# Convolution stage of `convolved_heads`: q, k and v all computed channel-major from one split copy of the raw tile, in two rotating PSUM banks, with k and v turned by PE transposes

A Trainium2 kernel in raw Bass, reviewed for correctness before it was run.

## The reference

~~~python
import numpy as np
import jax
import jax.numpy as jnp
def _softmax(x, axis=-1):
    return jax.nn.softmax(x, axis=axis)
def _gelu(x):
    return jax.nn.gelu(x, approximate=True)
def _silu(x):
    return jax.nn.silu(x)
def _sigmoid(x):
    return jax.nn.sigmoid(x)
def _layernorm(x, axis=-1, eps=1e-05):
    m = jnp.mean(x, axis=axis, keepdims=True)
    v = jnp.var(x, axis=axis, keepdims=True)
    return (x - m) / jnp.sqrt(v + eps)
def _scatter_add(tgt, idx, src, axis=0):
    return tgt.at[idx].add(src)
def _segment_sum(src, seg, n):
    return jax.ops.segment_sum(src, seg, n)
kernel_name = 'mk_conv_preact_d2_conv_nchw512_r2_d25f9b'
def setup_inputs(seed: int=0):
    np.random.seed(seed)
    _w = jnp.asarray
    def _rec_inputs():
        import jax
        import jax.numpy as jnp
        _gk = jax.random.key(seed)
        x = -0.0001546 + 1 * jax.random.normal(jax.random.fold_in(_gk, 1), (8, 256, 64, 64), jnp.float32)
        return x
    x = _rec_inputs()
    def _L0_conv_setup():
        import jax, jax.numpy as jnp
        import numpy as np
        WS = 8
        SHIFT = 4
        HEADS = 16
        key = jax.random.key(seed)
        k1, k2, k3 = jax.random.split(key, 3)
        x = jax.random.normal(k1, (16, 256, 64, 64), dtype=jnp.float32)
        w = jax.random.normal(k2, (HEADS, WS * WS, WS * WS), dtype=jnp.float32) * 0.02
        b = jax.random.normal(k3, (HEADS, WS * WS), dtype=jnp.float32) * 0.02
        return {'x': x, 'w': w, 'b': b}
    _L0_conv_all = _L0_conv_setup()
    _L0_conv_in = {k: v for k, v in _L0_conv_all.items() if k in ('w', 'b')}
    del _L0_conv_all
    def _L1_conv_setup():
        import jax, jax.numpy as jnp
        from jax import lax
        import numpy as np
        DIM = 8
        BN_EPS = 1e-05
        ATT_EPS = 1e-15
        key = jax.random.key(seed)
        ks = jax.random.split(key, 6)
        B, C, H, W = (2, 256, 64, 64)
        total_dim = 256
        c3 = 3 * total_dim
        x = jax.random.normal(ks[0], (B, C, H, W), dtype=jnp.float32)
        w_qkv = jax.random.normal(ks[1], (c3, C), dtype=jnp.float32) * 0.02
        w_dw = jax.random.normal(ks[2], (c3, 1, 5, 5), dtype=jnp.float32) * 0.05
        w_pw = jax.random.normal(ks[3], (c3, 8, 1, 1), dtype=jnp.float32) * 0.1
        w_proj = jax.random.normal(ks[4], (256, 2 * total_dim), dtype=jnp.float32) * 0.02
        bn_gamma = jnp.ones((256,), jnp.float32)
        bn_beta = jnp.zeros((256,), jnp.float32)
        bn_mean = jnp.zeros((256,), jnp.float32)
        bn_var = jnp.ones((256,), jnp.float32)
        return {'x': x, 'w_qkv': w_qkv, 'w_dw': w_dw, 'w_pw': w_pw, 'w_proj': w_proj, 'bn_gamma': bn_gamma, 'bn_beta': bn_beta, 'bn_mean': bn_mean, 'bn_var': bn_var}
    _L1_conv_all = _L1_conv_setup()
    _L1_conv_in = {k: v for k, v in _L1_conv_all.items() if k in ('w_qkv', 'w_dw', 'w_pw', 'w_proj', 'bn_gamma', 'bn_beta', 'bn_mean', 'bn_var')}
    del _L1_conv_all
    return {'x': x, 'L0_conv_w': _L0_conv_in['w'], 'L0_conv_b': _L0_conv_in['b'], 'L1_conv_w_qkv': _L1_conv_in['w_qkv'], 'L1_conv_w_dw': _L1_conv_in['w_dw'], 'L1_conv_w_pw': _L1_conv_in['w_pw'], 'L1_conv_w_proj': _L1_conv_in['w_proj'], 'L1_conv_bn_gamma': _L1_conv_in['bn_gamma'], 'L1_conv_bn_beta': _L1_conv_in['bn_beta'], 'L1_conv_bn_mean': _L1_conv_in['bn_mean'], 'L1_conv_bn_var': _L1_conv_in['bn_var']}
def reference(x, L0_conv_w, L0_conv_b, L1_conv_w_qkv, L1_conv_w_dw, L1_conv_w_pw, L1_conv_w_proj, L1_conv_bn_gamma, L1_conv_bn_beta, L1_conv_bn_mean, L1_conv_bn_var):
    import jax
    import jax.numpy as jnp
    def _L0_conv_ref(x, w, b):
        import jax, jax.numpy as jnp
        import numpy as np
        WS = 8
        SHIFT = 4
        HEADS = 16
        ws, shift, heads = (WS, SHIFT, HEADS)
        B, C, H, W = x.shape
        hd = C // heads
        ws2 = ws * ws
        x = jnp.transpose(x, (0, 2, 3, 1))
        Pl, Pr, Pt, Pb = (ws - shift, shift, ws - shift, shift)
        x = jnp.pad(x, ((0, 0), (Pt, Pb), (Pl, Pr), (0, 0)))
        _H, _W = (H + ws, W + ws)
        nWh, nWw = (_H // ws, _W // ws)
        xw = x.reshape(B, nWh, ws, nWw, ws, C)
        xw = jnp.transpose(xw, (0, 1, 3, 2, 4, 5)).reshape(-1, ws2, heads, hd)
        xw = jnp.transpose(xw, (0, 2, 1, 3))
        y = jnp.einsum('nhjd,hij->nhid', xw, w) + b[None, :, :, None]
        y = jnp.transpose(y, (0, 2, 1, 3)).reshape(-1, ws, ws, C)
        y = y.reshape(B, nWh, nWw, ws, ws, C)
        y = jnp.transpose(y, (0, 1, 3, 2, 4, 5)).reshape(B, _H, _W, C)
        y = y[:, Pt:_H - Pb, Pl:_W - Pr, :]
        return jnp.transpose(y, (0, 3, 1, 2))
    def _L1_conv_ref(x, w_qkv, w_dw, w_pw, w_proj, bn_gamma, bn_beta, bn_mean, bn_var):
        import jax, jax.numpy as jnp
        from jax import lax
        import numpy as np
        DIM = 8
        BN_EPS = 1e-05
        ATT_EPS = 1e-15
        B, C, H, W = x.shape
        dn = ('NCHW', 'OIHW', 'NCHW')
        qkv = jnp.einsum('bchw,oc->bohw', x, w_qkv)
        y = lax.conv_general_dilated(qkv, w_dw, (1, 1), [(2, 2), (2, 2)], feature_group_count=w_dw.shape[0], dimension_numbers=dn)
        y = lax.conv_general_dilated(y, w_pw, (1, 1), [(0, 0), (0, 0)], feature_group_count=w_pw.shape[0] // w_pw.shape[1], dimension_numbers=dn)
        mqkv = jnp.concatenate([qkv, y], axis=1)
        N = H * W
        mqkv = mqkv.reshape(B, -1, 3 * DIM, N)
        q = jax.nn.relu(mqkv[:, :, :DIM])
        k = jax.nn.relu(mqkv[:, :, DIM:2 * DIM])
        v = mqkv[:, :, 2 * DIM:]
        v = jnp.pad(v, ((0, 0), (0, 0), (0, 1), (0, 0)), constant_values=1.0)
        vk = jnp.einsum('bhdn,bhen->bhde', v, k)
        out = jnp.einsum('bhde,bhen->bhdn', vk, q)
        out = out[:, :, :-1] / (out[:, :, -1:] + ATT_EPS)
        out = out.reshape(B, -1, H, W)
        out = jnp.einsum('bchw,oc->bohw', out, w_proj)
        inv = bn_gamma / jnp.sqrt(bn_var + BN_EPS)
        out = out * inv[None, :, None, None] + (bn_beta - bn_mean * inv)[None, :, None, None]
        return out
    def _gn(v, G=32, eps=1e-05):
        B_, C_, H_, W_ = v.shape
        g = v.reshape(B_, G, C_ // G, H_, W_)
        m = jnp.mean(g, axis=(2, 3, 4), keepdims=True)
        s = jnp.var(g, axis=(2, 3, 4), keepdims=True)
        return ((g - m) / jnp.sqrt(s + eps)).reshape(v.shape)
    def _ln_c(v, eps=1e-06):
        m = jnp.mean(v, axis=1, keepdims=True)
        s = jnp.var(v, axis=1, keepdims=True)
        return (v - m) / jnp.sqrt(s + eps)
    def _ln_t(v, eps=1e-05):
        m = jnp.mean(v, axis=-1, keepdims=True)
        s = jnp.var(v, axis=-1, keepdims=True)
        return (v - m) / jnp.sqrt(s + eps)
    def _to_tokens(v):
        B_, C_, H_, W_ = v.shape
        return v.reshape(B_, C_, H_ * W_).transpose(0, 2, 1)
    def _from_tokens(t, like):
        B_, C_, H_, W_ = like.shape
        return t.transpose(0, 2, 1).reshape(B_, C_, H_, W_)
    x = x + _L0_conv_ref(_gn(x), L0_conv_w, L0_conv_b)
    x = x + _L1_conv_ref(_gn(x), L1_conv_w_qkv, L1_conv_w_dw, L1_conv_w_pw, L1_conv_w_proj, L1_conv_bn_gamma, L1_conv_bn_beta, L1_conv_bn_mean, L1_conv_bn_var)
    return x
_drawn_inputs = setup_inputs
def setup_inputs(seed=0):
    import zlib
    import numpy as np
    out = dict(_drawn_inputs(seed))
    spreads = {'L1_conv_bn_gamma': (1.0, 0.6),
     'L1_conv_bn_beta': (0.0, 0.1),
     'L1_conv_bn_mean': (0.0, 0.1),
     'L1_conv_bn_var': (1.0, 0.6)}
    factors = {'L0_conv_b': 2.844,
     'L1_conv_w_qkv': 8.0,
     'L1_conv_w_dw': 8.0,
     'L1_conv_w_pw': 8.0,
     'L1_conv_w_proj': 8.0}
    for name, (base, spread) in spreads.items():
        noise = np.random.default_rng([zlib.crc32(name.encode()), seed]).standard_normal(out[name].shape)
        drawn = base * np.exp(spread * noise) if base else spread * noise
        out[name] = jnp.asarray(drawn.astype(out[name].dtype))
    for name, factor in factors.items():
        out[name] = (out[name] * factor).astype(out[name].dtype)
    return out
~~~

## The kernel before

This version passed the check below.

Parts that the change does not touch are left out, as marked.

~~~python
from contextlib import ExitStack
import concourse.bass as bass
from concourse import mybir
F32 = mybir.dt.float32
F32R = mybir.dt.float32r
ALU = mybir.AluOpType
ACT = mybir.ActivationFunctionType
AX = mybir.AxisListType
P = 128
B, C, H, W = 8, 256, 64, 64
CT = C // P
GN_CH = 8
GN_EPS = 1e-5
WS, SHIFT, MIX_HEADS = 8, 4, 16
MIX_CH = C // MIX_HEADS
WIN_ROWS = (H + WS) // WS
PAIRS = (W + WS + 15) // 16
PAD_W = PAIRS * 16
WR = 3
GROUPS = WIN_ROWS // WR
GP = WR * PAIRS
FILLS = (GP + 1) // 2
D = 8
AH = 32
HT = P // D
QT = 6
NB = 16
PBK = NB + 1
PN = PBK * PBK
NPH = 16
POS = NB * NB
TAP = 8
BN_EPS = 1e-5
ATT_EPS = 1e-15
VW = P + 1
# ... lines 36 to 58 left out
STAT_LINKS = 11
# ... lines 60 to 83 left out
NORM_CHAIN = 7
# ... lines 85 to 92 left out
def norm_tiles(sb, sem_of, tag):
    T = {n: sb(f"{tag}_{n}", [P, CT], F32) for n in
# ... lines 95 to 97 left out
def make_constants(nc, ctx, K):
    def sb(name, shape):
        return ctx.enter_context(nc.sbuf_tensor(name, shape, F32))
# ... lines 101 to 105 left out
    with ExitStack() as c2:
        done = c2.enter_context(nc.semaphore("const_done"))
# ... lines 108 to 131 left out
def window_mixing(nc, K, x_in, w_mix, b_mix, x1_dram):
    with ExitStack() as ctx:
        def sb(name, shape, dt=F32):
            return ctx.enter_context(nc.sbuf_tensor(name, shape, dt))
        def psum(name, shape):
            return ctx.enter_context(nc.psum_tensor(name, shape, F32))
        def sem(name):
            return ctx.enter_context(nc.semaphore(name))
# ... lines 140 to 166 left out
        N_T, N_M, N_K = GROUPS * FILLS, GROUPS * MIX_HEADS // 2, WIN_ROWS
# ... lines 168 to 198 left out
        def _(act):
            for f in range(MIX_HEADS // 4):
                act.wait_ge(w_turned, f + 1)
                act.activation(wT[:, 4 * f:4 * f + 4, :].rearrange("p h m -> p (h m)"), t_ps[:, f % 2, :],
                               ACT.Copy).then_inc(w_ready, 1)
            act.wait_ge(pad_zero, 1)
            norm_std(act, 0, T, ns)
            def normalise(b, par):
# ... lines 207 to 218 left out
                act.wait_ge(xn_ready, b + 1)
                act.activation(T["used"][:, 0:1], T["sc"][:, 0:1], ACT.Copy).then_inc(ns["scaled"], 1)
            def body(i, last_body):
                for par in range(2):
                    b = 2 * i + par
                    normalise(b, par)
                    for g in range(GROUPS):
                        at_least(act, m_full, N_M * b + (MIX_HEADS // 2) * (g - 1))
                        for f in range(FILLS):
# ... lines 228 to 230 left out
                            act.activation(xT[:, (g + par) % 2, 2 * f:2 * f + np_, :].rearrange("p a c -> p (a c)"),
                                           t_ps[:, n % 2, 0:np_ * C], ACT.Copy).then_inc(t_taken, 1)
                        if g == 2 and not (last_body and par == 1):
                            norm_std(act, b + 1, T, ns)
            over_image_pairs(act, body)
        @block.tensor
        def _(pe):
# ... lines 238 to 244 left out
            norm_group_sums(pe, 0, T, mv, stat_ps, K["gavg"], ns)
            def turn(b, g):
                for f in range(FILLS):
                    n = FILLS * g + f
# ... lines 249 to 268 left out
            def turn_back(b, g, par):
                pe.wait_ge(m_taken, N_M * b + (MIX_HEADS // 2) * (g + 1))
                for r in range(WR):
                    wy = WR * g + r
                    at_least(pe, k_taken, N_K * b + wy)
                    for q in range(PAIRS):
                        for ct in range(CT):
                            dst = k_ps[:, ct, P * q:P * q + P] if q < 4 else k_ps[:, 2, P * ct:P * ct + P]
                            last = pe.transpose(dst, yT[:, (g + par) % 2, PAIRS * r + q, P * ct:P * ct + P], K["ident"][:, :])
                    last.then_inc(k_full, 1)
            def body(i, last_body):
                for par in range(2):
# ... lines 281 to 295 left out
        def _(dve):
# ... lines 297 to 318 left out
            def add_bias(b, g, par):
                for hp in range(MIX_HEADS // 2):
# ... lines 321 to 327 left out
                    bb = bias[:, 2 * hp:2 * hp + 2].unsqueeze(2).unsqueeze(3).broadcast_to([P, 2, GP, MIX_CH])
                    dve.tensor_tensor(out, src, bb, ALU.add).then_inc(m_taken, 1)
            def add_rows(b, g, par):
                img = x[par][:, :, :].rearrange("p t (h w) -> p t h w", w=W)
                for r in range(WR):
# ... lines 333 to 335 left out
                    y1 = y0 + r1 - r0
                    dve.wait_ge(k_full, N_K * b + wy + 1)
                    for ct in range(CT):
                        quad = k_ps[:, ct, :].rearrange("p (q r c) -> p r q c", q=4, c=16)
# ... lines 340 to 345 left out
                        last = dve.tensor_tensor(right, right, edge[:, r0:r1, 0:SHIFT], ALU.add)
                    last.then_inc(k_taken, 1)
                return last
            def body(i, last_body):
                for par in range(2):
# ... lines 351 to 364 left out
                    add_rows(b, 2, par)
                    dve.wait_ge(k_taken, N_K * (b + 1))
                    dve.tensor_copy(T["dm"][:, 0:1], T["sc"][:, 0:1]).then_inc(x1_done, 1)
            over_image_pairs(dve, body)
def projections(nc, K, w_qkv, x1_dram, qkv_dram):
    with ExitStack() as ctx:
        def sb(name, shape, dt=F32):
            return ctx.enter_context(nc.sbuf_tensor(name, shape, dt))
        def psum(name, shape):
            return ctx.enter_context(nc.psum_tensor(name, shape, F32))
        def sem(name):
            return ctx.enter_context(nc.semaphore(name))
        NCH = 8
        TILES = (2, 4, 3, 5, 0, 1)
# ... lines 379 to 421 left out
        def _(sp):
            for t in range(QT):
                src = w_qkv.rearrange("(h k c) i -> k h c i", k=3, c=D)[t // 2, HT * (t % 2):HT * (t % 2) + HT, :, :]
                for h in range(HT):
                    sp.dma_start(w_raw[D * h:D * h + D, t, :], src[h, :, :]).then_inc(w_loaded, 16)
            own = Own(sp, w_loaded)
            def body(i, last):
                for par in range(2):
                    b = 2 * i + par
                    for n in range(NCH):
                        c = place(n)
                        p0 = 4 * ((n // 2 + 2) % 4) + 2 * ((n + 1) % 2)
                        own.wait_ge(staged, NCH * b + n + 1)
                        for t in (2, 4, 3, 5):
                            sp.dma_start(qkv_dram[P * t:P * t + P, p0:p0 + 2, b, :], stage[:, c, t, :, :])\
                                .then_inc(stored[c], 16)
                        own.wait_ge(q_ready, NCH * b + n + 1)
                        own.wait_ge(q_ready_v, NCH * b + n + 1)
                        for t in (0, 1):
                            sp.dma_start(qkv_dram[P * t:P * t + P, p0:p0 + 2, b, :], stage[:, c, t, :, :])\
# ... lines 442 to 448 left out
        def _(pool):
            pool.memset(stage[:, :, :, :, :], 0.0).then_inc(zeroed, 1)
            pool.memset(vT[:, :, :, P:VW], 1.0).then_inc(zeroed, 1)
            pool.wait_ge(zeroed, 2)
            def body(i, last_body):
# ... lines 454 to 465 left out
        def _(act):
# ... lines 467 to 471 left out
            for f in range(3):
                act.wait_ge(w_turned, f + 1)
                act.activation(wh[:, :, P * 2 * f:P * 2 * f + 2 * P], t_ps[:, f % 2, :].rearrange("p (c m) -> p c m", c=CT),
                               ACT.Copy).then_inc(w_split, 1)
                act.wait_ge(w_split, 2 * f + 2)
            norm_std(act, 0, T, ns)
            act.wait_ge(zeroed, 2)
            def split(b, n, par):
                if n == 0:
                    act.wait_ge(ns["scale"], b + 1)
# ... lines 482 to 489 left out
                if n == NCH - 1:
                    act.activation(T["used"][:, 0:1], T["nb"][:, 0:1], ACT.Copy).then_inc(ns["scaled"], 1)
                at_least(act, o_full, QT * (NCH * b + n - 1))
                act.activation(xh[:, n % 2, :, :], xn[:, n % 2, :, :], ACT.Copy).then_inc(xh_ready, 1)
            def body(i, last_body):
                for par in range(2):
                    b = 2 * i + par
                    split(b, 0, par)
                    for n in range(NCH):
# ... lines 499 to 501 left out
                        for u in range(2):
                            act.wait_ge(o_full, o0 + 2 * u + 1)
                            if u == 0:
                                at_least(act, staged, NCH * b + n - 1)
                                at_least(act, t_full, 4 * (NCH * b + n - 1))
                            act.activation(kv[:, n % 2, 2 * u, :], o_ps[:, (2 * u) % 3, :], ACT.Copy).then_inc(kv_ready, 1)
                        act.wait_ge(o_full, o0 + 5)
                        stage_free(act, b, n)
                        act.activation(inside(0, n), dense(o_ps[:, 1, :]), ACT.Copy).then_inc(q_ready, 1)
                        for u in range(2):
                            act.wait_ge(t_full, 4 * (NCH * b + n) + 2 * u + 1)
# ... lines 513 to 523 left out
        def _(pe):
            pe.wait_ge(w_loaded, 16 * QT * HT)
            for f in range(3):
                at_least(pe, w_split, 2 * (f - 1))
# ... lines 528 to 535 left out
            def product(b, n, j):
# ... lines 537 to 556 left out
                last.then_inc(o_full, 1)
            def turn(b, n, u):
                at_least(pe, k_turned, 2 * (NCH * b + n) + u)
                at_least(pe, v_turned, 2 * (NCH * b + n) + u)
# ... lines 561 to 596 left out
        def _(dve):
            chain = Chain(dve, ns["chain"])
            for f in range(3):
                dve.wait_ge(w_split, 2 * f + 1)
                hi = wh[:, :, P * 2 * f:P * 2 * f + 2 * P]
                dve.tensor_tensor(wl[:, :, P * 2 * f:P * 2 * f + 2 * P], t_ps[:, f % 2, :].rearrange("p (c m) -> p c m", c=CT),
                                  hi.bitcast(F32), ALU.subtract).then_inc(w_split, 1)
            def moments(b, par, i, ct):
                if ct == 0:
# ... lines 606 to 616 left out
            dve.wait_ge(zeroed, 2)
            def split(b, n):
                dve.wait_ge(xh_ready, NCH * b + n + 1)
                dve.tensor_tensor(xl[:, n % 2, :, :], xn[:, n % 2, :, :], xh[:, n % 2, :, :].bitcast(F32),
                                  ALU.subtract).then_inc(xl_ready, 1)
            def body(i, last_body):
                for par in range(2):
# ... lines 624 to 627 left out
                    for n in range(NCH):
                        if n + 1 < NCH:
                            split(b, n + 1)
                        if n == NCH - 1:
                            dve.wait_ge(xn_ready, NCH * (b + 1))
                            dve.tensor_copy(T["t1"][:, 0:1], K["ident"][:, 0:1]).then_inc(x_free, 1)
                        o0 = QT * (NCH * b + n)
                        for u in range(2):
# ... lines 636 to 642 left out
                        for u in range(2):
                            dve.wait_ge(t_full, 4 * (NCH * b + n) + 2 * u + 2)
                            at_least(dve, vk_full, NCH * b + n)
                            dve.tensor_copy(vT[:, u, :, 0:P], t_ps[:, 1, :].rearrange("p (a c) -> p a c", a=4))\
                                .then_inc(v_turned, 1)
                        if nxt and n in (2, 4):
                            moments(b + 1, npar, ni, 0 if n == 2 else 1)
                        if nxt and n == 6:
                            scale(b + 1)
                    dve.wait_ge(vk_full, NCH * (b + 1))
# ... lines 653 to 661 left out
def convolved_heads(nc, K, w_dw, w_pw, taps_dram, qkv_dram, att_dram):
    with ExitStack() as ctx:
        def sb(name, shape, dt=F32):
            return ctx.enter_context(nc.sbuf_tensor(name, shape, dt))
        def psum(name, shape):
            return ctx.enter_context(nc.psum_tensor(name, shape, F32))
        def sem(name):
            return ctx.enter_context(nc.semaphore(name))
        STEPS = B // 2
        TT = TAP * TAP
        ROWS = PBK * NB
        dw = sb("dw", [P, QT, 25])
        flip = sb("flip", [P, QT, 25])
        shifted = sb("shifted", [P, QT, NPH, TT])
        taps = sb("taps", [P, QT * HT, TT])
        pw_raw = sb("pw_raw", [P, QT, D])
        pw_rep = sb("pw_rep", [P, QT, NPH, D])
        pw = sb("pw", [P, QT * HT, D])
        wprod = sb("wprod", [P, 3, TT, D])
        wh = [sb(f"wh{i}", [P, 3, TT * D], F32R) for i in range(2)]
        wl = [sb(f"wl{i}", [P, 3, TT * D], F32R) for i in range(2)]
        raw = [sb(f"raw{i}", [P, 3, 2 * PN]) for i in range(2)]
        qh = [sb(f"qh{i}", [P, 2 * PN], F32R) for i in range(2)]
        ql = [sb(f"ql{i}", [P, 2 * PN], F32R) for i in range(2)]
        kvh = [sb(f"kvh{i}", [P, 4, 2, ROWS], F32R) for i in range(2)]
        kvl = [sb(f"kvl{i}", [P, 4, 2, ROWS], F32R) for i in range(2)]
        qy = sb("qy", [P, 2, 512])
        kT = sb("ykT", [P, 4, P])
        vT = sb("yvT", [P, 4, VW])
        diag = sb("diag", [P, 2, VW])
        mask1 = sb("mask1", [P, VW])
        vkr = sb("vkr", [P, 2, D])
        vkb = sb("vkb", [P, 2, P])
        ksb = sb("ksb", [P, 2, P])
        den = sb("den", [P, 512])
        rec = sb("rec", [P, 512])
        att = sb("att", [P, 2, 512])
        q_ps, k_ps, v_ps = psum("q_ps", [P, 512]), psum("k_psum", [P, 512]), psum("v_ps", [P, 512])
        vk_ps, t1_ps = psum("yvk_ps", [P, 512]), psum("t1_ps", [P, 512])
        out_ps, den_ps = psum("out_ps", [P, 512]), psum("den_ps", [P, 512])
        dw_loaded, pw_loaded, taps_out, taps_loaded = sem("dw_loaded"), sem("pw_loaded"), sem("taps_out"), sem("taps_loaded")
        init, turned, pw_ready = sem("init"), sem("pw_turned"), sem("pw_ready")
        raw_loaded = [sem(f"raw_loaded{i}") for i in range(2)]
        hi_ready, lo_ready, lo_ready_q = sem("hi_ready"), sem("lo_ready"), sem("lo_ready_q")
        w_prod, w_hi, w_lo = sem("w_prod"), sem("w_hi"), sem("w_lo")
        q_full, k_full, v_full = sem("q_full"), sem("yk_full"), sem("v_full")
        q_taken, k_taken, v_taken = sem("q_taken"), sem("yk_taken"), sem("v_taken")
        vk_full, diag_ready, t1_full, bd_ready = sem("yvk_full"), sem("diag_ready"), sem("t1_full"), sem("bd_ready")
        out_full, out_taken = sem("out_full"), sem("out_taken")
        stored = [sem(f"att_stored{i}") for i in range(2)]
        link = sem("y_chain")
        lo_div = sem("div_chain")
        qkv_v = qkv_dram.rearrange("(k h c) p b n -> k h p c (b n)", k=3, c=D)
        att_v = att_dram.rearrange("(h d) p b n -> h p d (b n)", d=D)
        block = ctx.enter_context(nc.Block())
        def steps_of(i):
            for hp in range(2):
                for j in range(STEPS):
                    yield hp, 2 * i + hp, j, 2 * STEPS * i + STEPS * hp + j
        @block.sync
        def _(sp):
            own = Own(sp, init)
            for t in range(QT):
                rows = w_dw.rearrange("(h k c) i y x -> k h c (i y x)", k=3, c=D)[t // 2, HT * (t % 2):HT * (t % 2) + HT, :, :]
                sp.dma_start(dw[:, t, :], rows).then_inc(dw_loaded, 16)
                rows = w_pw.rearrange("(h k o) c y x -> k h o (c y x)", k=3, o=D)[t // 2, HT * (t % 2):HT * (t % 2) + HT, :, :]
                sp.dma_start(pw_raw[:, t, :], rows).then_inc(pw_loaded, 16)
            sp.wait_ge(init, 3)
# ... lines 730 to 732 left out
            for p in range(NPH):
                src = taps_dram.rearrange("t (h c) p n -> p c (t h) n", c=D)[p, :, :, :]
                sp.dma_start(taps[D * p:D * p + D, :, :], src).then_inc(taps_loaded, 16)
            def store(h, j, s):
                own.wait_ge(out_taken, s + 1)
                sp.dma_start(att_v[h, :, :, 2 * POS * j:2 * POS * j + 2 * POS], att[:, j % 2, :]).then_inc(stored[j % 2], 16)
            def body(i, last):
                for hp, h, j, s in steps_of(i):
                    if not isinstance(s, int) or s >= 2:
                        own.wait_ge(hi_ready, s - 1)
                        own.wait_ge(lo_ready, s - 1)
                        own.wait_ge(lo_ready_q, s - 1)
                    for k in range(3):
                        sp.dma_start(raw[j % 2][:, k, :], qkv_v[k, h, :, :, 2 * PN * j:2 * PN * j + 2 * PN])\
                            .then_inc(raw_loaded[j % 2], 16)
                    if not isinstance(s, int) or s >= STEPS:
                        store(h - 1, j, s - STEPS)
            over_head_pairs(sp, body)
            for j in range(STEPS):
                store(AH - 1, j, STEPS * (AH - 1) + j)
            for c in range(2):
                sp.wait_ge(stored[c], 16 * STEPS * AH // 2)
        @block.gpsimd
        def _(pool):
            pool.memset(shifted[:, :, :, :], 0.0).then_inc(init, 1)
            def weights_low(h, par):
                pool.wait_ge(w_hi, h + 1)
                at_least(pool, v_full, STEPS * (h - 1))
                pool.tensor_tensor(wl[par][:, :, :], wprod[:, :, :, :].rearrange("p k a o -> p k (a o)"),
                                   wh[par][:, :, :].bitcast(F32), ALU.subtract).then_inc(w_lo, 1)
            def split_q(s, j):
                pool.wait_ge(hi_ready, s + 1)
                pool.tensor_tensor(ql[j % 2][:, :], raw[j % 2][:, 0, :], qh[j % 2][:, :].bitcast(F32), ALU.subtract)\
                    .then_inc(lo_ready_q, 1)
            weights_low(0, 0)
            split_q(0, 0)
            def body(i, last):
                for hp, h, j, s in steps_of(i):
                    end = last and hp == 1
                    if not (end and j == STEPS - 1):
                        split_q(s + 1, j + 1)
                    if j == 2 and not end:
                        weights_low(h + 1, 1 - hp)
            over_head_pairs(pool, body)
        @block.scalar
        def _(act):
            act.wait_ge(pw_loaded, 16 * QT)
            act.activation(pw_rep[:, :, :, :], pw_raw[:, :, :].unsqueeze(2).broadcast_to([P, QT, NPH, D]), ACT.Copy)\
                .then_inc(pw_ready, 1)
            act.wait_ge(turned, 1)
            act.activation(pw[:, 0:4 * HT, :].rearrange("p g o -> p (g o)"), q_ps[:, :], ACT.Copy).then_inc(pw_ready, 1)
            act.activation(pw[:, 4 * HT:6 * HT, :].rearrange("p g o -> p (g o)"), k_ps[:, 0:2 * P], ACT.Copy)\
                .then_inc(pw_ready, 1)
            def weights_high(h, par):
                act.wait_ge(w_prod, h + 1)
                at_least(act, v_full, STEPS * (h - 1))
                act.activation(wh[par][:, :, :], wprod[:, :, :, :].rearrange("p k a o -> p k (a o)"), ACT.Copy)\
                    .then_inc(w_hi, 1)
            def split(s, j, use):
                act.wait_ge(raw_loaded[j % 2], 48 * use)
                at_least(act, v_full, s - 1)
                act.activation(qh[j % 2][:, :], raw[j % 2][:, 0, :], ACT.Copy)
                grid = raw[j % 2][:, 1:3, :].rearrange("p k (b y x) -> p (k b) y x", b=2, x=PBK)
                for dx in range(2):
                    last = act.activation(kvh[j % 2][:, :, dx, :].rearrange("p a (y x) -> p a y x", x=NB),
                                          grid[:, :, :, dx:dx + NB], ACT.Copy)
                last.then_inc(hi_ready, 1)
            weights_high(0, 0)
            split(0, 0, 1)
            def body(i, last):
                for hp, h, j, s in steps_of(i):
                    end = last and hp == 1
                    if not (end and j == STEPS - 1):
                        split(s + 1, j + 1, 4 * i + 2 * hp + (j + 1) // 2 + 1)
                    act.wait_ge(q_full, s + 1)
                    act.activation(qy[:, j % 2, :], q_ps[:, :], ACT.Relu).then_inc(q_taken, 1)
                    if j == 2 and not end:
                        weights_high(h + 1, 1 - hp)
                    act.wait_ge(k_full, s + 1)
                    at_least(act, vk_full, s)
                    act.activation(kT[:, :, :].rearrange("p a c -> p (a c)"), k_ps[:, :], ACT.Relu).then_inc(k_taken, 1)
            over_head_pairs(act, body)
        @block.tensor
        def _(pe):
            pe.wait_ge(pw_ready, 1)
            for t in range(QT):
                dst = q_ps[:, P * t:P * t + P] if t < 4 else k_ps[:, P * (t - 4):P * (t - 4) + P]
                last = pe.transpose(dst, pw_rep[:, t, :, :].rearrange("p a c -> p (a c)"), K["ident"][:, :])
            last.then_inc(turned, 1)
            pe.wait_ge(pw_ready, 3)
            pe.wait_ge(init, 5)
            def conv_q(s, j, par):
                pe.wait_ge(hi_ready, s + 1)
                pe.wait_ge(lo_ready_q, s + 1)
                at_least(pe, q_taken, s)
                k = 0
                for dy in range(2):
                    for dx in range(2):
                        o = (1 - dx) * 4 * TAP * D + (1 - dy) * P
                        for w, d in ((wh, qh), (wl, qh), (wh, ql)):
                            src = d[j % 2][:, :].rearrange("p (b y x) -> p b y x", b=2, x=PBK)[:, :, dy:dy + NB, dx:dx + NB]
                            last = pe.matmul(q_ps[:, :], w[par][:, 0, o:o + P], src, start=(k == 0), stop=(k == 11))
                            k += 1
                last.then_inc(q_full, 1)
            def conv_kv(s, j, par, kind, ps, full):
                for b in range(2):
                    for half in range(2):
                        a = 2 * b + half
                        k = 0
                        for dy in range(2):
                            for dx in range(2):
                                o = (1 - dx) * 4 * TAP * D + (1 - dy) * P
                                m = (8 * half + dy) * NB
                                for w, d in ((wh, kvh), (wl, kvh), (wh, kvl)):
                                    last = pe.matmul(ps[:, P * a:P * a + P], d[j % 2][:, 2 * (kind - 1) + b, dx, m:m + P],
                                                     w[par][:, kind, o:o + P], start=(k == 0), stop=(k == 11))
                                    k += 1
                last.then_inc(full, 1)
            def sum_vk(s):
                pe.wait_ge(k_taken, s + 1)
                pe.wait_ge(v_taken, s + 1)
                at_least(pe, diag_ready, s)
                for b in range(2):
                    for half in range(2):
                        a = 2 * b + half
                        last = pe.matmul(vk_ps[:, VW * b:VW * b + VW], kT[:, a, :], vT[:, a, :],
                                         start=(half == 0), stop=(half == 1))
                last.then_inc(vk_full, 1)
            def sum_phases(s):
# ... lines 862 to 865 left out
            def attend(s, j):
                pe.wait_ge(bd_ready, s + 1)
                at_least(pe, out_taken, s)
                for ps, w in ((out_ps, vkb), (den_ps, ksb)):
                    for b in range(2):
                        last = pe.matmul(ps[:, POS * b:POS * b + POS], w[:, b, :], qy[:, j % 2, POS * b:POS * b + POS],
                                         start=True, stop=True)
                last.then_inc(out_full, 1)
            def body(i, last):
                for hp, h, j, s in steps_of(i):
                    pj = (j + 1) % 2
                    prev = not isinstance(s, int) or s >= 1
                    if j == 0:
                        pe.wait_ge(w_lo, h + 1)
                    conv_q(s, j, hp)
                    if prev:
                        sum_vk(s - 1)
                    pe.wait_ge(lo_ready, s + 1)
                    at_least(pe, k_taken, s)
                    conv_kv(s, j, hp, 1, k_ps, k_full)
                    if prev:
                        sum_phases(s - 1)
                    at_least(pe, v_taken, s)
                    conv_kv(s, j, hp, 2, v_ps, v_full)
                    if prev:
                        attend(s - 1, pj)
            over_head_pairs(pe, body)
            s = AH * STEPS - 1
            sum_vk(s)
            sum_phases(s)
            attend(s, 1)
        @block.vector
        def _(dve):
            dve.wait_ge(dw_loaded, 16 * QT)
            dve.wait_ge(init, 1)
            for k in range(25):
# ... lines 902 to 905 left out
            for p in range(NPH):
                py, px = p // 4, p % 4
                grid = shifted[:, :, p, :].rearrange("p t (d u q) -> p d t u q", d=2, q=4)
                dve.tensor_copy(grid[:, 0, :, py:py + 5, px:4], fl[:, :, :, 0:4 - px])
                last = dve.tensor_copy(grid[:, 1, :, py:py + 5, 0:px + 1], fl[:, :, :, 4 - px:5])
            last.then_inc(init, 1)
            dve.tensor_copy(mask1[:, 0:P], K["gmask"][:, :]).then_inc(init, 1)
            dve.memset(mask1[:, P:VW], 1.0)
            dve.memset(vT[:, :, P:VW], 1.0).then_inc(init, 1)
            dve.wait_ge(pw_ready, 3)
            dve.wait_ge(taps_loaded, 16 * NPH)
            dve.wait_ge(init, 5)
            chain = Chain(dve, link)
            def weights(h):
                at_least(dve, w_lo, h)
                at_least(dve, w_hi, h)
                tv = taps[:, :, :].rearrange("p (k h) n -> p k h n", k=3)[:, :, bass.ds(h, 1), :]
                pv = pw[:, :, :].rearrange("p (k h) o -> p k h o", k=3)[:, :, bass.ds(h, 1), :]
                tv = tv.rearrange("p k a n -> p k (a n)").unsqueeze(3).broadcast_to([P, 3, TT, D])
                pv = pv.broadcast_to([P, 3, TT, D])
                dve.tensor_tensor(wprod[:, :, :, :], tv, pv, ALU.mult).then_inc(w_prod, 1)
            def split(s, j):
                dve.wait_ge(hi_ready, s + 1)
                grid = raw[j % 2][:, 1:3, :].rearrange("p k (b y x) -> p (k b) y x", b=2, x=PBK)
                for dx in range(2):
                    hi = kvh[j % 2][:, :, dx, :].rearrange("p a (y x) -> p a y x", x=NB)
                    lo = kvl[j % 2][:, :, dx, :].rearrange("p a (y x) -> p a y x", x=NB)
                    last = dve.tensor_tensor(lo, grid[:, :, :, dx:dx + NB], hi.bitcast(F32), ALU.subtract)
                last.then_inc(lo_ready, 1)
            def keep_diagonal(s):
                dve.wait_ge(vk_full, s + 1)
                dve.tensor_tensor(diag[:, :, :], vk_ps[:, 0:2 * VW].rearrange("p (b n) -> p b n", b=2),
                                  mask1[:, :].unsqueeze(1).broadcast_to([P, 2, VW]), ALU.mult).then_inc(diag_ready, 1)
            def spread(s):
                dve.wait_ge(t1_full, s + 1)
                t1 = t1_ps[:, 0:2 * VW].rearrange("p (b n) -> p b n", b=2)
                chain.base, chain.n = s, 0
                chain(dve.tensor_reduce(vkr[:, :, :], t1[:, :, 0:P].rearrange("p b (a d) -> p b d a", d=D), AX.X, ALU.add))
# ... lines 944 to 949 left out
            link2 = Chain(dve, lo_div)
            def divide(s, j, stored_use):
                dve.wait_ge(out_full, s + 1)
                link2.base, link2.n = 2 * s, 0
                link2(dve.tensor_scalar(den[:, :], den_ps[:, :], ATT_EPS, None, ALU.add))
                link2(dve.reciprocal(rec[:, :], den[:, :]))
                at_least(dve, stored[j % 2], 16 * stored_use)
                dve.tensor_tensor(att[:, j % 2, :], out_ps[:, :], rec[:, :], ALU.mult).then_inc(out_taken, 1)
            weights(0)
            split(0, 0)
            def body(i, last):
                for hp, h, j, s in steps_of(i):
                    end = last and hp == 1
                    prev = not isinstance(s, int) or s >= 1
                    if prev:
                        keep_diagonal(s - 1)
                    if not (end and j == STEPS - 1):
                        split(s + 1, j + 1)
                    if prev:
                        spread(s - 1)
                    dve.wait_ge(v_full, s + 1)
                    at_least(dve, vk_full, s)
                    dve.tensor_copy(vT[:, :, 0:P], v_ps[:, :].rearrange("p (a c) -> p a c", a=4)).then_inc(v_taken, 1)
                    if j == 1 and not end:
                        weights(h + 1)
                    if prev:
                        divide(s - 1, (j - 1) % 2, 4 * i + 2 * hp + (j - 1) // 2)
            over_head_pairs(dve, body)
            s = AH * STEPS - 1
            keep_diagonal(s)
            spread(s)
            divide(s, 1, AH * STEPS // 2 - 1)
def output(nc, K, w_proj, gamma, beta, mean, var, x1_dram, qkv_dram, att_dram, out_dram):
    with ExitStack() as ctx:
        def sb(name, shape, dt=F32):
            return ctx.enter_context(nc.sbuf_tensor(name, shape, dt))
        def psum(name, shape):
            return ctx.enter_context(nc.psum_tensor(name, shape, F32))
        def sem(name):
            return ctx.enter_context(nc.semaphore(name))
        KT = 4
        CH = 4
# ... lines 992 to 1038 left out
        def _(pool):
            def body(i, last):
                for par in range(2):
# ... lines 1042 to 1045 left out
                    for hb in range(2):
                        g = 2 * b + hb
                        if isinstance(g, int) and g == 1:
                            pool.wait_ge(ready, 2 + KT)
                        if not isinstance(g, int) or g >= 2:
                            pool.wait_ge(z_full, CH * (g - 1))
# ... lines 1052 to 1058 left out
        def _(act):
            act.wait_ge(std_in, 1)
            act.activation(bn["std"][:, :], bn["ve"][:, :], ACT.Sqrt).then_inc(std_out, 1)
            for kt in range(KT):
                act.wait_ge(turned, kt + 1)
                act.activation(projT[:, kt, :], z_ps[:, 0, kt % 2, 0:C], ACT.Copy).then_inc(ready, 1)
            act.wait_ge(turned, KT + 1)
            act.activation(spread[:, :, :].rearrange("p t c -> p (t c)"), z_ps[:, 1, 0, 0:2 * P], ACT.Copy).then_inc(ready, 1)
            for n in range(2 * B):
                b, t = n // 2, n % 2
                act.wait_ge(turned, KT + 2 + 2 * n)
                act.activation(vkT[:, t, :], bc_ps[:, 0, 0:P], ACT.Copy).then_inc(ready, 1)
                act.wait_ge(turned, KT + 3 + 2 * n)
                act.activation(fold_all[:, b, t, :], bc_ps[:, 1, 0:C], ACT.Copy).then_inc(ready, 1)
            def body(i, last):
                for par in range(2):
# ... lines 1075 to 1097 left out
        def _(pe):
            for kt in range(KT):
                if kt == 0:
                    pe.wait_ge(ready, 2)
                at_least(pe, ready, 2 + kt - 1)
                for o in range(CT):
# ... lines 1104 to 1108 left out
            for n in range(2 * B):
                b, t = n // 2, n % 2
                pe.wait_ge(link_vk, n + 1)
                pe.wait_ge(ready, 2 + KT + 1 + 2 * n)
                pe.transpose(bc_ps[:, 0, 0:P], vkm[:, n % 2, :], K["ident"][:, :]).then_inc(turned, 1)
                pe.wait_ge(ready, 2 + KT + 2 + 2 * n)
                pe.matmul(bc_ps[:, 1, 0:C], vkT[:, t, :], projT[:, t, :], start=True, stop=True).then_inc(turned, 1)
            pe.wait_ge(ready, 2 + KT + 1 + 4 * B)
            def denominators(g, hb, par, b):
                pe.wait_ge(q_relu, g + 1)
# ... lines 1119 to 1170 left out
        def _(dve):
# ... lines 1172 to 1184 left out
            for o in range(CT):
                last = dve.tensor_scalar(prs[:, o, :], pr_raw[:, o, :], bn["inv"][:, o:o + 1], None, ALU.mult)
            last.then_inc(ready, 1)
            chain(dve.memset(pick[:, :, :, :], 0.0))
            heads = K["gmask"][:, :].rearrange("p (h c) -> p h c", c=D)[:, :, 0]
            for t in range(2):
                for r in range(4):
                    last = dve.tensor_copy(pick[:, t, r, HT * t:HT * t + HT], heads)
            last.then_inc(ready, 1)
            dve.wait_ge(ready, 2)
            for n in range(2 * B):
                b, t = n // 2, n % 2
# ... lines 1197 to 1232 left out
def build(nc, a, out, scratch):
    with ExitStack() as ctx:
        K = {}
# ... lines 1236 to 1241 left out
_INS = ["x", "L0_conv_w", "L0_conv_b", "L1_conv_w_qkv", "L1_conv_w_dw", "L1_conv_w_pw", "L1_conv_w_proj",
        "L1_conv_bn_gamma", "L1_conv_bn_beta", "L1_conv_bn_mean", "L1_conv_bn_var"]
def kernel(**inputs):
# ... lines 1245 to 1249 left out
    for name in _INS:
        arr = np.ascontiguousarray(inputs[name])
        arrays[f"in_{name}"] = arr
        aps[name] = nc.dram_tensor(f"in_{name}", arr.shape, mybir.dt.from_np(arr.dtype), kind="ExternalInput").ap()
    out = nc.dram_tensor("out_0", (B, C, H, W), F32, kind="ExternalOutput").ap()
    scratch = {
        "x1": nc.dram_tensor("x1_scratch", (B, C, H * W), F32, kind="Internal").ap(),
        "qkv": nc.dram_tensor("qkv_scratch", (3 * C, NPH, B, PN), F32, kind="Internal").ap(),
        "att": nc.dram_tensor("att_scratch", (C, NPH, B, POS), F32, kind="Internal").ap(),
        "taps": nc.dram_tensor("tap_scratch", (QT, P, NPH, TAP * TAP), F32, kind="Internal").ap(),
# ... lines 1260 to 1264 left out
~~~

## The change

The stage computed k and v position-major with many 128-column matmuls, which needed two x-shifted dense copies of the k and v data, split on ACT and DVE. Now all three kinds use the 512-column form that q already had: one ACT copy makes the float32r high part `dh`, one Pool subtract makes the low part `dl`, and each kind takes twelve matmuls into alternating halves of `c_ps`. ACT and DVE bring k and v out to `ky` and `vy`, PE transposes them in four blocks each, and the turned results go to `kT` and `vT` as before. This cuts the matmul count and takes the split work off DVE.

~~~diff
--- before.py
+++ after.py
@@ -668,9 +668,8 @@
         def sem(name):
             return ctx.enter_context(nc.semaphore(name))
         STEPS = B // 2
         TT = TAP * TAP
-        ROWS = PBK * NB
         dw = sb("dw", [P, QT, 25])
         flip = sb("flip", [P, QT, 25])
         shifted = sb("shifted", [P, QT, NPH, TT])
         taps = sb("taps", [P, QT * HT, TT])
@@ -680,13 +679,13 @@
         wprod = sb("wprod", [P, 3, TT, D])
         wh = [sb(f"wh{i}", [P, 3, TT * D], F32R) for i in range(2)]
         wl = [sb(f"wl{i}", [P, 3, TT * D], F32R) for i in range(2)]
         raw = [sb(f"raw{i}", [P, 3, 2 * PN]) for i in range(2)]
-        qh = [sb(f"qh{i}", [P, 2 * PN], F32R) for i in range(2)]
-        ql = [sb(f"ql{i}", [P, 2 * PN], F32R) for i in range(2)]
-        kvh = [sb(f"kvh{i}", [P, 4, 2, ROWS], F32R) for i in range(2)]
-        kvl = [sb(f"kvl{i}", [P, 4, 2, ROWS], F32R) for i in range(2)]
+        dh = [sb(f"dh{i}", [P, 3, 2 * PN], F32R) for i in range(2)]
+        dl = [sb(f"dl{i}", [P, 3, 2 * PN], F32R) for i in range(2)]
         qy = sb("qy", [P, 2, 512])
+        ky = sb("ky", [P, 512])
+        vy = sb("vy", [P, 512])
         kT = sb("ykT", [P, 4, P])
         vT = sb("yvT", [P, 4, VW])
         diag = sb("diag", [P, 2, VW])
         mask1 = sb("mask1", [P, VW])
@@ -695,18 +694,20 @@
         ksb = sb("ksb", [P, 2, P])
         den = sb("den", [P, 512])
         rec = sb("rec", [P, 512])
         att = sb("att", [P, 2, 512])
-        q_ps, k_ps, v_ps = psum("q_ps", [P, 512]), psum("k_psum", [P, 512]), psum("v_ps", [P, 512])
+        c_ps = psum("c_ps", [P, 2, 512])
+        kt_ps, vt_ps = psum("kt_ps", [P, 512]), psum("vt_ps", [P, 512])
         vk_ps, t1_ps = psum("yvk_ps", [P, 512]), psum("t1_ps", [P, 512])
         out_ps, den_ps = psum("out_ps", [P, 512]), psum("den_ps", [P, 512])
         dw_loaded, pw_loaded, taps_out, taps_loaded = sem("dw_loaded"), sem("pw_loaded"), sem("taps_out"), sem("taps_loaded")
         init, turned, pw_ready = sem("init"), sem("pw_turned"), sem("pw_ready")
         raw_loaded = [sem(f"raw_loaded{i}") for i in range(2)]
-        hi_ready, lo_ready, lo_ready_q = sem("hi_ready"), sem("lo_ready"), sem("lo_ready_q")
+        hi_ready, lo_ready = sem("hi_ready"), sem("lo_ready")
         w_prod, w_hi, w_lo = sem("w_prod"), sem("w_hi"), sem("w_lo")
-        q_full, k_full, v_full = sem("q_full"), sem("yk_full"), sem("v_full")
-        q_taken, k_taken, v_taken = sem("q_taken"), sem("yk_taken"), sem("v_taken")
+        c_full, q_out, k_out, v_out = sem("c_full"), sem("q_out"), sem("k_out"), sem("v_out")
+        kt_full, vt_full = sem("kt_full"), sem("vt_full")
+        k_taken, v_taken = sem("yk_taken"), sem("yv_taken")
         vk_full, diag_ready, t1_full, bd_ready = sem("yvk_full"), sem("diag_ready"), sem("t1_full"), sem("bd_ready")
         out_full, out_taken = sem("out_full"), sem("out_taken")
         stored = [sem(f"att_stored{i}") for i in range(2)]
         link = sem("y_chain")
@@ -740,9 +741,8 @@
                 for hp, h, j, s in steps_of(i):
                     if not isinstance(s, int) or s >= 2:
                         own.wait_ge(hi_ready, s - 1)
                         own.wait_ge(lo_ready, s - 1)
-                        own.wait_ge(lo_ready_q, s - 1)
                     for k in range(3):
                         sp.dma_start(raw[j % 2][:, k, :], qkv_v[k, h, :, :, 2 * PN * j:2 * PN * j + 2 * PN])\
                             .then_inc(raw_loaded[j % 2], 16)
                     if not isinstance(s, int) or s >= STEPS:
@@ -756,22 +756,22 @@
         def _(pool):
             pool.memset(shifted[:, :, :, :], 0.0).then_inc(init, 1)
             def weights_low(h, par):
                 pool.wait_ge(w_hi, h + 1)
-                at_least(pool, v_full, STEPS * (h - 1))
+                at_least(pool, c_full, 3 * STEPS * (h - 1))
                 pool.tensor_tensor(wl[par][:, :, :], wprod[:, :, :, :].rearrange("p k a o -> p k (a o)"),
                                    wh[par][:, :, :].bitcast(F32), ALU.subtract).then_inc(w_lo, 1)
-            def split_q(s, j):
+            def split(s, j):
                 pool.wait_ge(hi_ready, s + 1)
-                pool.tensor_tensor(ql[j % 2][:, :], raw[j % 2][:, 0, :], qh[j % 2][:, :].bitcast(F32), ALU.subtract)\
-                    .then_inc(lo_ready_q, 1)
+                pool.tensor_tensor(dl[j % 2][:, :, :], raw[j % 2][:, :, :], dh[j % 2][:, :, :].bitcast(F32), ALU.subtract)\
+                    .then_inc(lo_ready, 1)
             weights_low(0, 0)
-            split_q(0, 0)
+            split(0, 0)
             def body(i, last):
                 for hp, h, j, s in steps_of(i):
                     end = last and hp == 1
                     if not (end and j == STEPS - 1):
-                        split_q(s + 1, j + 1)
+                        split(s + 1, j + 1)
                     if j == 2 and not end:
                         weights_low(h + 1, 1 - hp)
             over_head_pairs(pool, body)
         @block.scalar
@@ -779,75 +779,71 @@
             act.wait_ge(pw_loaded, 16 * QT)
             act.activation(pw_rep[:, :, :, :], pw_raw[:, :, :].unsqueeze(2).broadcast_to([P, QT, NPH, D]), ACT.Copy)\
                 .then_inc(pw_ready, 1)
             act.wait_ge(turned, 1)
-            act.activation(pw[:, 0:4 * HT, :].rearrange("p g o -> p (g o)"), q_ps[:, :], ACT.Copy).then_inc(pw_ready, 1)
-            act.activation(pw[:, 4 * HT:6 * HT, :].rearrange("p g o -> p (g o)"), k_ps[:, 0:2 * P], ACT.Copy)\
+            act.activation(pw[:, 0:4 * HT, :].rearrange("p g o -> p (g o)"), c_ps[:, 0, :], ACT.Copy).then_inc(pw_ready, 1)
+            act.activation(pw[:, 4 * HT:6 * HT, :].rearrange("p g o -> p (g o)"), c_ps[:, 1, 0:2 * P], ACT.Copy)\
                 .then_inc(pw_ready, 1)
             def weights_high(h, par):
                 act.wait_ge(w_prod, h + 1)
-                at_least(act, v_full, STEPS * (h - 1))
+                at_least(act, c_full, 3 * STEPS * (h - 1))
                 act.activation(wh[par][:, :, :], wprod[:, :, :, :].rearrange("p k a o -> p k (a o)"), ACT.Copy)\
                     .then_inc(w_hi, 1)
             def split(s, j, use):
                 act.wait_ge(raw_loaded[j % 2], 48 * use)
-                at_least(act, v_full, s - 1)
-                act.activation(qh[j % 2][:, :], raw[j % 2][:, 0, :], ACT.Copy)
-                grid = raw[j % 2][:, 1:3, :].rearrange("p k (b y x) -> p (k b) y x", b=2, x=PBK)
-                for dx in range(2):
-                    last = act.activation(kvh[j % 2][:, :, dx, :].rearrange("p a (y x) -> p a y x", x=NB),
-                                          grid[:, :, :, dx:dx + NB], ACT.Copy)
-                last.then_inc(hi_ready, 1)
+                at_least(act, c_full, 3 * (s - 1))
+                act.activation(dh[j % 2][:, :, :], raw[j % 2][:, :, :], ACT.Copy).then_inc(hi_ready, 1)
             weights_high(0, 0)
             split(0, 0, 1)
             def body(i, last):
                 for hp, h, j, s in steps_of(i):
                     end = last and hp == 1
                     if not (end and j == STEPS - 1):
                         split(s + 1, j + 1, 4 * i + 2 * hp + (j + 1) // 2 + 1)
-                    act.wait_ge(q_full, s + 1)
-                    act.activation(qy[:, j % 2, :], q_ps[:, :], ACT.Relu).then_inc(q_taken, 1)
+                    act.wait_ge(c_full, 3 * s + 1)
+                    act.activation(qy[:, j % 2, :], c_ps[:, j % 2, :], ACT.Relu).then_inc(q_out, 1)
                     if j == 2 and not end:
                         weights_high(h + 1, 1 - hp)
-                    act.wait_ge(k_full, s + 1)
+                    act.wait_ge(c_full, 3 * s + 2)
+                    at_least(act, kt_full, s)
+                    act.activation(ky[:, :], c_ps[:, (j + 1) % 2, :], ACT.Relu).then_inc(k_out, 1)
+                    act.wait_ge(kt_full, s + 1)
                     at_least(act, vk_full, s)
-                    act.activation(kT[:, :, :].rearrange("p a c -> p (a c)"), k_ps[:, :], ACT.Relu).then_inc(k_taken, 1)
+                    act.activation(kT[:, :, :].rearrange("p a c -> p (a c)"), kt_ps[:, :], ACT.Copy).then_inc(k_taken, 1)
             over_head_pairs(act, body)
         @block.tensor
         def _(pe):
             pe.wait_ge(pw_ready, 1)
             for t in range(QT):
-                dst = q_ps[:, P * t:P * t + P] if t < 4 else k_ps[:, P * (t - 4):P * (t - 4) + P]
+                dst = c_ps[:, t // 4, P * (t % 4):P * (t % 4) + P]
                 last = pe.transpose(dst, pw_rep[:, t, :, :].rearrange("p a c -> p (a c)"), K["ident"][:, :])
             last.then_inc(turned, 1)
             pe.wait_ge(pw_ready, 3)
             pe.wait_ge(init, 5)
-            def conv_q(s, j, par):
-                pe.wait_ge(hi_ready, s + 1)
-                pe.wait_ge(lo_ready_q, s + 1)
-                at_least(pe, q_taken, s)
+            def convolve(s, j, par, kind):
+                if kind == 0:
+                    pe.wait_ge(lo_ready, s + 1)
+                if kind == 0:
+                    at_least(pe, k_out, s)
+                elif kind == 1:
+                    at_least(pe, v_out, s)
+                else:
+                    pe.wait_ge(q_out, s + 1)
                 k = 0
                 for dy in range(2):
                     for dx in range(2):
                         o = (1 - dx) * 4 * TAP * D + (1 - dy) * P
-                        for w, d in ((wh, qh), (wl, qh), (wh, ql)):
-                            src = d[j % 2][:, :].rearrange("p (b y x) -> p b y x", b=2, x=PBK)[:, :, dy:dy + NB, dx:dx + NB]
-                            last = pe.matmul(q_ps[:, :], w[par][:, 0, o:o + P], src, start=(k == 0), stop=(k == 11))
+                        for w, d in ((wh, dh), (wl, dh), (wh, dl)):
+                            src = d[j % 2][:, kind, :].rearrange("p (b y x) -> p b y x", b=2, x=PBK)[:, :, dy:dy + NB, dx:dx + NB]
+                            last = pe.matmul(c_ps[:, (j + kind) % 2, :], w[par][:, kind, o:o + P], src,
+                                             start=(k == 0), stop=(k == 11))
                             k += 1
-                last.then_inc(q_full, 1)
-            def conv_kv(s, j, par, kind, ps, full):
-                for b in range(2):
-                    for half in range(2):
-                        a = 2 * b + half
-                        k = 0
-                        for dy in range(2):
-                            for dx in range(2):
-                                o = (1 - dx) * 4 * TAP * D + (1 - dy) * P
-                                m = (8 * half + dy) * NB
-                                for w, d in ((wh, kvh), (wl, kvh), (wh, kvl)):
-                                    last = pe.matmul(ps[:, P * a:P * a + P], d[j % 2][:, 2 * (kind - 1) + b, dx, m:m + P],
-                                                     w[par][:, kind, o:o + P], start=(k == 0), stop=(k == 11))
-                                    k += 1
+                last.then_inc(c_full, 1)
+            def turn(s, src, ps, ready, taken, full):
+                pe.wait_ge(ready, s + 1)
+                at_least(pe, taken, s)
+                for a in range(4):
+                    last = pe.transpose(ps[:, P * a:P * a + P], src[:, P * a:P * a + P], K["ident"][:, :])
                 last.then_inc(full, 1)
             def sum_vk(s):
                 pe.wait_ge(k_taken, s + 1)
                 pe.wait_ge(v_taken, s + 1)
@@ -876,20 +872,19 @@
                     pj = (j + 1) % 2
                     prev = not isinstance(s, int) or s >= 1
                     if j == 0:
                         pe.wait_ge(w_lo, h + 1)
-                    conv_q(s, j, hp)
+                    convolve(s, j, hp, 0)
                     if prev:
                         sum_vk(s - 1)
-                    pe.wait_ge(lo_ready, s + 1)
-                    at_least(pe, k_taken, s)
-                    conv_kv(s, j, hp, 1, k_ps, k_full)
+                    convolve(s, j, hp, 1)
                     if prev:
                         sum_phases(s - 1)
-                    at_least(pe, v_taken, s)
-                    conv_kv(s, j, hp, 2, v_ps, v_full)
+                    convolve(s, j, hp, 2)
+                    turn(s, ky, kt_ps, k_out, k_taken, kt_full)
                     if prev:
                         attend(s - 1, pj)
+                    turn(s, vy, vt_ps, v_out, v_taken, vt_full)
             over_head_pairs(pe, body)
             s = AH * STEPS - 1
             sum_vk(s)
             sum_phases(s)
@@ -923,16 +918,8 @@
                 pv = pw[:, :, :].rearrange("p (k h) o -> p k h o", k=3)[:, :, bass.ds(h, 1), :]
                 tv = tv.rearrange("p k a n -> p k (a n)").unsqueeze(3).broadcast_to([P, 3, TT, D])
                 pv = pv.broadcast_to([P, 3, TT, D])
                 dve.tensor_tensor(wprod[:, :, :, :], tv, pv, ALU.mult).then_inc(w_prod, 1)
-            def split(s, j):
-                dve.wait_ge(hi_ready, s + 1)
-                grid = raw[j % 2][:, 1:3, :].rearrange("p k (b y x) -> p (k b) y x", b=2, x=PBK)
-                for dx in range(2):
-                    hi = kvh[j % 2][:, :, dx, :].rearrange("p a (y x) -> p a y x", x=NB)
-                    lo = kvl[j % 2][:, :, dx, :].rearrange("p a (y x) -> p a y x", x=NB)
-                    last = dve.tensor_tensor(lo, grid[:, :, :, dx:dx + NB], hi.bitcast(F32), ALU.subtract)
-                last.then_inc(lo_ready, 1)
             def keep_diagonal(s):
                 dve.wait_ge(vk_full, s + 1)
                 dve.tensor_tensor(diag[:, :, :], vk_ps[:, 0:2 * VW].rearrange("p (b n) -> p b n", b=2),
                                   mask1[:, :].unsqueeze(1).broadcast_to([P, 2, VW]), ALU.mult).then_inc(diag_ready, 1)
@@ -955,22 +942,21 @@
                 link2(dve.reciprocal(rec[:, :], den[:, :]))
                 at_least(dve, stored[j % 2], 16 * stored_use)
                 dve.tensor_tensor(att[:, j % 2, :], out_ps[:, :], rec[:, :], ALU.mult).then_inc(out_taken, 1)
             weights(0)
-            split(0, 0)
             def body(i, last):
                 for hp, h, j, s in steps_of(i):
                     end = last and hp == 1
                     prev = not isinstance(s, int) or s >= 1
                     if prev:
                         keep_diagonal(s - 1)
-                    if not (end and j == STEPS - 1):
-                        split(s + 1, j + 1)
-                    if prev:
                         spread(s - 1)
-                    dve.wait_ge(v_full, s + 1)
+                    dve.wait_ge(c_full, 3 * s + 3)
+                    at_least(dve, vt_full, s)
+                    dve.tensor_copy(vy[:, :], c_ps[:, j % 2, :]).then_inc(v_out, 1)
+                    dve.wait_ge(vt_full, s + 1)
                     at_least(dve, vk_full, s)
-                    dve.tensor_copy(vT[:, :, 0:P], v_ps[:, :].rearrange("p (a c) -> p a c", a=4)).then_inc(v_taken, 1)
+                    dve.tensor_copy(vT[:, :, 0:P], vt_ps[:, :].rearrange("p (a c) -> p a c", a=4)).then_inc(v_taken, 1)
                     if j == 1 and not end:
                         weights(h + 1)
                     if prev:
                         divide(s - 1, (j - 1) % 2, 4 * i + 2 * hp + (j - 1) // 2)
~~~

## The check

The check is the build for the chip, then a run in the instruction-level simulator with its race detector on. The run must end, and the outputs must be finite and agree with the reference within bounds. The ways it can end:

A. it passes
B. a data race: two accesses to the same memory (SBUF, PSUM or DRAM) that nothing orders, a PSUM bank conflict among them
C. a semaphore race: a wait that different increments can meet, or an increment or clear that is not ordered with a wait and can change what the wait sees
D. deadlock or hang: instructions wait on each other for ever, whether the build finds the cycle, the simulator stops, or the run times out
E. NaN or inf turns up in an output or on the way
F. wrong values: finite, but they differ from the reference by more than the check allows
G. a read of memory that was never written or still holds another tile's data, or an access out of bounds
H. the build refuses the kernel: no space, an operand or instruction that the hardware rules do not allow, or a check of the builder such as low-precision accumulation
I. the chip stops the program with an error

## The review, before the run

**`c_ps` rotation (least trusted).** Convolution n = 3s+kind writes bank `(j + kind) % 2`. STEPS is 4, so j has the parity of s and the bank is n % 2, also where j wraps from 3 to 0. Each convolution must therefore wait for the reader of n−2:
- Kind 0 follows k of step s−1: `at_least(pe, k_out, s)`.
- Kind 1 follows v of step s−1: `at_least(pe, v_out, s)`.
- Kind 2 follows q of the same step: `pe.wait_ge(q_out, s + 1)`.

All three are exact. The readers use `j % 2` for q, `(j + 1) % 2` for k and `j % 2` for v, after `c_full` 3s+1, 3s+2 and 3s+3. PE is the only incrementer of `c_full`. No two engines touch one bank unordered. The set-up transposes also use `c_ps`, and `pe.wait_ge(pw_ready, 3)` covers both ACT reads.

**PSUM space.** `c_ps` takes 2 banks, `kt_ps`/`vt_ps` 2, `vk_ps`/`t1_ps` 2 and `out_ps`/`den_ps` 2. That is exactly the 8 banks the Trainium skill's "PSUM — Partial Sum Buffer" page gives. The other phases allocate in their own ExitStacks.

**Split buffers.**
- ACT overwrites `dh` for step s+1 after `c_full` ≥ 3s, when the last user (step s−1) is finished.
- Pool's `dl` write waits for `hi_ready` ≥ s+2 and inherits that order.
- PE drops its `hi_ready` wait, but `lo_ready` implies it through Pool. The weights already rely on the same chain, with `wh` covered by `w_lo`.
- `raw` is reloaded for step s after `hi_ready` and `lo_ready` reach s−1. Pool's one subtract now covers q, k and v, so dropping `lo_ready_q` loses nothing.

**Weights.** The wait `3 * STEPS * (h - 1)` on `c_full`, called with h+1, means 12h convolutions: all of heads 0 to h−1. That frees the `wh`/`wl` slot.

**Transposes.**
- `ky` is rewritten after `kt_full` ≥ s, and `vy` after `vt_full` ≥ s.
- `kt_ps` and `vt_ps` are rewritten after `k_taken` and `v_taken` ≥ s.
- `kT` and `vT` are rewritten after `vk_full` ≥ s.
- `qy[j % 2]` was last read by `attend(s-2)`, which precedes conv 0 of step s on PE.
- `attend(s-1)` no longer has a `q_taken` wait before it, but kind 2 of step s−1 waited for `q_out` ≥ s.

**Deadlock, one trip.**
- PE conv 0 needs `lo_ready` s+1 and `k_out` s, both from trip s−1. `sum_vk(s-1)` needs `k_taken` and `v_taken` s, fed by both turns of trip s−1.
- DVE `keep_diagonal` then feeds `sum_phases`, and `spread` feeds `attend`.
- Kind 2 needs ACT's q copy, which needs only `c_full` 3s+1 after its split.
- The k turn needs ACT's k copy, which needs `c_full` 3s+2. At j = 2 it also needs `w_prod` h+2, issued by DVE at j = 1.
- The v turn needs `v_out` s+1, which needs `c_full` 3s+3 and `spread(s-1)`, fed by the earlier `sum_phases`. `attend(s-1)`, which stands before that turn, needs only `bd_ready` s and `out_taken` s−1.
- `divide(s-1)` needs the store of s−3. SP issues it on trip s+1 after needing `hi_ready` and `lo_ready` s, and `out_taken` s−2 from the earlier `divide(s-3)`.

There is no cycle. The tail finds `k_taken` and `v_taken` at 128. `end` skips the last split on both ACT and Pool.

**Layout.** Old block a = 2b+half held positions 128a to 128a+127 as (y, x). The new columns are b·256+16y+x, so block a of the transpose is the same set. The weight slice `o:o+P` is unchanged. ReLU before the transpose commutes. v has no ReLU, and its ones column is still set at start.

**Shapes, space, numerics.** The windowed moving operand is the one q already used, shifted by an even 578 elements. Stationary weights as float32r also had a q precedent. SBUF falls: `dh`+`dl`+`ky`+`vy` is 31,840 bytes per partition against 44,064. One more semaphore is used, and the largest `c_full` is 384. The three-term products are unchanged, and the added turns are fp32 transposes of the kind already used. The full [P, 512] output is one accumulation group per bank.

**Remaining doubt.** `sum_phases` and part of `spread` are not shown, but their PE and DVE order is the same as before. New tensor names could clash with unseen ones.

A 90%, B 3%, C 1%, D 2%, E 0.5%, F 1%, G 0.5%, H 1.5%, I 0.5%

Forecast: A.

## The result

The version passed the check.

## Why

The pass fits the order that the printed code sets up. No other attempt and no run with a part left out is shown, so the slips named below are not run.

**Bank rotation.** `c_ps[:, (j + kind) % 2, :]` serves three convolutions a step from two banks. With `STEPS = B // 2` = 4, j and s have the same parity, so convolution 3s+kind always lands in the bank of the one two before it. `convolve` waits for exactly that bank's reader: `k_out` ≥ s for q, `v_out` ≥ s for k, and `pe.wait_ge(q_out, s + 1)` for v. The readers index the same bank after `c_full` 3s+1, 3s+2 and 3s+3.

Asking for only `q_out` ≥ s before kind 2 would let PE overwrite q while ACT reads it. An odd STEPS would put v of a head's last step and q of the next head's first step in one bank, where `k_out` does not name the v reader; PE's v turn of that last step, which stands before the next q convolution, has already waited for `v_out`.

**Split tiles.** ACT's `at_least(act, c_full, 3 * (s - 1))`, called with s+1, asks for 3s, so step s−1 has finished with that half of `dh`. Pool's write to `dl` follows `hi_ready`, so it inherits that order. PE's single `lo_ready` wait implies `hi_ready`, because Pool waits for `hi_ready` before the subtract that increments `lo_ready`. SP reloads `raw` only after both counters reach s−1, and Pool's one subtract now reads all three kinds. Leaving the bound at `s - 1`, without the factor 3, would have made this wait too weak on its own. ACT's wait for `kt_full` ≥ s in trip s−1 would still have held the copy back, because that turn follows the v convolution of step s−1 on PE.

**Weights.** The bound was scaled in both places as `3 * STEPS * (h - 1)`. For head h+1 it is 12h, which is every convolution up to head h−1, the last user of that weight half.

**Turns.** `ky` and `vy` are rewritten after `kt_full` and `vt_full` ≥ s, the PSUM tiles after `k_taken` and `v_taken` ≥ s, and `kT` and `vT` after `vk_full` ≥ s.

**Progress.** In PE's order, `sum_phases(s - 1)` stands before the v turn. In DVE's order, `spread(s - 1)` stands before the v copy. PE's v turn waits for DVE's `v_out`, and DVE's spread waits for PE's `t1_full`, which PE has already issued. With `sum_phases` after the v turn, each engine would have waited for the other.

**Values.** The three products `(wh, dh), (wl, dh), (wh, dl)` and the weight slice are the same as before. Column b·256+16y+x, cut in blocks of 128, gives the old block 2b+half. ReLU acts on each element, so doing it before the transpose changes nothing. Each group fills its whole bank and starts with `start=(k == 0)`, so no neighbour group in the bank can be cleared.

The result says only that the check was met. It does not show how close the outputs came to the bounds, nor whether the version is faster.

## On a chip

The buffer order rests on semaphores and on PE's program order in the code rather than on simulated timing, so it should carry over to a chip. Whether the float32r split keeps the same accuracy on silicon and whether the change saves time are open; nothing shown settles either.

## The review in hindsight

The forecast was right. The deciding step was numbering the convolutions 3s+kind, tying j's parity to s through STEPS = 4, and matching each of the three waits to the reader two convolutions back. That closed the most exposed place with counts.

The deadlock walk did the rest. It placed both turns in PE's order and checked that everything DVE and ACT need from PE before `v_out` and `k_out` is issued earlier on PE, and that ACT's `w_prod` wait at j = 2 is met by DVE at j = 1. The changed waits were also scaled with real numbers, 3s for `dh` and 12h for the weights.

The arithmetic holds up: 31,840 against 44,064 bytes, eight PSUM banks, 384 as the largest `c_full`, and 128 at the tail. There is no real flaw to name. The doubts left over concern lines left out above: `sum_phases` and part of `spread`, whose place in the order is visible, and unseen tensor names, which the build accepted.

## What to carry to other kernels

When several results come to share one rotating buffer, number the uses across all trips and check that each write waits for the reader of the use one rotation earlier, also where the loop index wraps. When several counters are merged into one, check that the increments come in one fixed order, and restate every wait on them, in every engine, with the new increments per step and the place of the needed increment within the step. When an engine takes on a hand-off in the middle of its trip, list what the other engine does before answering, and check that whatever this needs from the first engine has already been issued there.
